# A change to a kernel

A Trainium2 kernel in raw Bass. Each change is traced through the code before it is run; then its result is given, and at the end why.

## The inputs

From the reference program:

~~~python
kernel_name = 'mk_vit_tower_cls_d1_tok_img1024_r4_2eb281'
~~~

The reference program's inputs, by name, type and shape:

~~~text
x: float32 [16, 3, 256, 256]
cls_tok: float32 [1, 1, 256]
L0_attn_in_proj_w: float32 [768, 256]
L0_attn_in_proj_b: float32 [768]
L0_attn_out_w: float32 [256, 256]
L0_attn_out_b: float32 [256]
L0_ffn_w1: float32 [1024, 256]
L0_ffn_conv_w: float32 [1024, 1, 3]
L0_ffn_conv_b: float32 [1024]
L0_ffn_w2: float32 [256, 1024]
~~~

## The kernel

This version passes the check below. Parts that the changes do not touch are left out, as marked.

~~~python
from contextlib import ExitStack
import concourse.bass as bass
from concourse import mybir
ALU = mybir.AluOpType
ACT = mybir.ActivationFunctionType
AX = mybir.AxisListType.X
F32 = mybir.dt.float32
F16 = mybir.dt.float16
BF16 = mybir.dt.bfloat16
I32 = mybir.dt.int32
P = 128
B, CH, H, W = 16, 3, 256, 256
D = 256
S = H + 1
TOPK = 27
SCALE_SLOTS = ((), (), (0, 1), (2, 3), (4, 5, 6), (7,), (8,), (), (9, 10), (11, 12, 13), (14, 15), ())
TAKE_SLOTS = ((), (), (), (0, 1), (2, 3), (4, 5, 6), (7,), (), (8,), (9, 10), (11, 12, 13), (14, 15))
SILU_SLOTS = (6, 9)
TILE_SLOTS = tuple((2 * k, 2 * k + 1) for k in range(8)) + ((),)
TAIL_SILU = (5, 8)
GB = 4
GROUPS = B // GB
BLK = P // GB
ROWS = H // BLK
ROW9 = ROWS + 1
PAIRS = ROWS // 2
PADW = W + 2
SLOTS = 32
HEADS, HD = 16, 16
HEADS_HALF = HEADS // 2
FF = 1024
FT = FF // P
DT = D // P
HI_MASK = -4096
QGRID = 1.5 * 2.0 ** 11
RGRID = 1.5 * 2.0 ** 12
ROUND = 1.5 * 2.0 ** 23
TINY = 1e-36
EPS = 1e-5
C_IDENT, C_IOTA, C_MEAN, C_MEANC, C_ONES = 0, 128, 256, 384, 512
C_MASKH = 640
C_COL = C_MASKH + HEADS_HALF
K_NRGRID, K_TINY, K_ROWBASE, K_KEEP, K_FIRST, K_EPS = range(6)
C_WIDTH = C_COL + 6
# ... lines 45 to 54 left out
    c[:, C_ONES:C_ONES + P] = 1.0
    c[:, C_MASKH:C_MASKH + HEADS_HALF] = p[:, None] // HD == np.arange(HEADS_HALF)[None]
    c[:, C_COL + K_NRGRID] = -RGRID
    c[:, C_COL + K_TINY] = TINY
    c[:, C_COL + K_ROWBASE] = SLOTS * p + SLOTS - 1
    c[:, C_COL + K_KEEP] = p % SLOTS != SLOTS - 1
    c[:, C_COL + K_FIRST] = p % BLK == 0
    c[:, C_COL + K_EPS] = EPS
    return c
class Chain:
    def __init__(self, eng, sem, base=0, lag=0):
        self.eng, self.sem, self.base, self.lag, self.n = eng, sem, base, lag, 0
    def __call__(self, ins):
        self.n += 1
        ins.then_inc(self.sem, 1)
        if self.n > self.lag:
            self.eng.wait_ge(self.sem, self.base + self.n - self.lag)
    def all(self):
        self.eng.wait_ge(self.sem, self.base + self.n)
    def row(self, f):
        if f == 1:
            self.all()
def tower_kernel(nc, x, cls_tok, w_in, b_qk, b_v, w_out, b_out, w1, conv_w, conv_b, w2, const, out):
    U_STEPS = 60
    NORM_STEPS = 50
    G_STEPS = 40
    TILE_STEPS = 30
    QUANT_STEPS = FT
    IMG_IN = 16 * (CH + 2) * GB
    OUT_DONE = 16 * (GB + 1)
    with ExitStack() as ctx:
        def sb(name, shape, dt=F32):
            return ctx.enter_context(nc.sbuf_tensor(name, shape, dt))
        def sem(name):
            return ctx.enter_context(nc.semaphore(name))
        banks = [ctx.enter_context(nc.psum_tensor(f"bank{i}", [P, 512], F32)) for i in range(8)]
        cst = sb("cst", [P, C_WIDTH])
        ident = cst[:, C_IDENT:C_IDENT + P]
        iota = cst[:, C_IOTA:C_IOTA + P]
        ones = cst[:, C_ONES:C_ONES + P]
        mask_h = cst[:, C_MASKH:C_MASKH + HEADS_HALF]
        def col(k, n=P):
            return cst[0:n, C_COL + k:C_COL + k + 1]
        identb = sb("identb", [P, P], BF16)
        img = sb("img", [P, CH, ROWS + 2, PADW])
        h9 = sb("h9", [P, ROW9, D])
        ycls = sb("ycls", [P, 1, D])
        out9 = sb("out9", [P, ROW9, D])
# ... lines 103 to 125 left out
        def arena(name, words):
            mem, used = sb(name, [P, words]), [0]
            def take(n):
                used[0] += n
                assert used[0] <= words, (name, used)
                return mem[:, used[0] - n:used[0]]
            def again():
                used[0] = 0
            return take, again
        take, again = arena("arena1", 18 * CH * W)
        tmp = [[take(CH * W).rearrange("p (c w) -> p c w", c=CH) for _ in range(7)] for _ in range(2)]
# ... lines 137 to 147 left out
        qtokT = take(DT * P).rearrange("p (t n) -> p t n", t=DT)
        qT = take(DT * P).rearrange("p (t n) -> p t n", t=DT)
        onecls = take(P)
        kT = take(2 * DT * S).rearrange("p (f t n) -> p f t n", f=2, t=DT)
        V = take(2 * 2 * D).rearrange("p (f t n) -> p f t n", f=2, t=2)
        qbd = take(DT * HEADS_HALF * SLOTS).rearrange("p (t h q) -> p t h q", t=DT, q=SLOTS)
        attn = take(4 * S).rearrange("p (g n) -> p g n", g=4)
        attnT = take(2 * 2 * 2 * P).rearrange("p (f t n) -> p f t n", f=2, t=2)
        attnT2 = take(2 * 2 * P).rearrange("p (f n) -> p f n", f=2)
        ctxm = take(DT * HEADS_HALF * SLOTS).rearrange("p (t h q) -> p t h q", t=DT, q=SLOTS)
        ctxT = take(DT * P).rearrange("p (t n) -> p t n", t=DT)
        osel = qtokT.rearrange("p t n -> p (t n)")
        sm = take(4 * 4).rearrange("p (k g) -> p k g", k=4)
        again()
        f4 = take(FT * ROW9 * P).rearrange("p (t j b r) -> p t j b r", t=FT, j=ROW9, b=GB)
        def fq_tile(t):
            room = f4[:, t - 1, :, :, :].rearrange("p j b r -> p (j b r)") if t else xT.rearrange("p t b n -> p (t b n)")
            return room[:, 0:ROW9 * P // 2].bitcast(BF16)
        gpad = sb("gpad", [P, 4, S + 2])
        ydw = xT.rearrange("p t b n -> p (t b) n")
        clsT = sb("clsT", [P, DT])
        vcls = sb("vcls", [1, D])
        idle = sb("idle", [P, 48])
        rowB = sb("rowB", [P, GB, S])
        zq = sb("zq", [P, ROW9, D], BF16)
        fmax = zq[:, :, :].rearrange("p r d -> p (r d)").bitcast(F32).rearrange("p (j b r) -> p j b r", j=ROW9, b=GB)
        s2B = fmax
        zT = sb("zT", [P, DT, GB, S], BF16)
        def diagonal(t, k):
            if t < 4:
                room, first = win.rearrange("p t n -> p (t n)"), 0
            elif t < 7:
                room, first = onehotT.rearrange("p r n -> p (r n)"), 4
            else:
                room, first = wout.rearrange("p t n -> p (t n)"), 7
            at = (t - first) * 3 + k
            return room[:, at * P:(at + 1) * P]
        def y_row(j):
            return y8[:, j, :] if j < ROWS else ycls[:, 0, :]
        e_dram = nc.dram_tensor("e_dram", [P, ROWS], F32).ap()
        s_dram = nc.dram_tensor("s_dram", [P, ROWS], F32).ap()
        c_dram = nc.dram_tensor("c_dram", [P, 1], F32).ap()
        ec_dram = nc.dram_tensor("ec_dram", [1, 1], F32).ap()
        table_in = sem("table_in")
        const_in = sem("const_in")
        w1_in, w2_in = sem("w1_in"), sem("w2_in")
        img_in = sem("img_in")
        pads_zero = sem("pads_zero")
        vstep_u = sem("vstep_u"); vstep = sem("vstep"); vstep0 = sem("vstep0")
        maxsq = sem("maxsq"); squares2 = sem("squares2")
        gpad_zero = sem("gpad_zero")
        vnorm = sem("vnorm"); vtiles = sem("vtiles"); vquant = sem("vquant")
        h_saved = sem("h_saved")
        diagonals = sem("diagonals")
        conv_psum = sem("conv_psum"); conv_taken = sem("conv_taken")
        weights_in = sem("weights_in")
        vcls_psum = sem("vcls_psum"); sum2 = sem("sum2"); mean2 = sem("mean2")
        gy_ready = sem("gy_ready"); gx_ready = sem("gx_ready"); mags = sem("mags")
        edge_moved = sem("edge_moved")
        maxima = sem("maxima"); recips = sem("recips")
        quot = sem("quot"); qgrid = sem("qgrid")
        ratio = sem("ratio"); rgrid = sem("rgrid"); hisq = sem("hisq")
        resid = sem("resid"); residsq = sem("residsq")
        arg = sem("arg"); halfrecip = sem("halfrecip")
        root16 = sem("root16"); root16sq = sem("root16sq")
        rstep = sem("rstep"); rstepsq = sem("rstepsq")
        root_in = sem("root_in"); root_seed = sem("root_seed")
        wabs = sem("wabs"); wsum = sem("wsum")
        root2 = sem("root2")
        ctxT_ready = sem("ctxT_ready")
        d_ready = sem("d_ready"); squares = sem("squares")
        y_ready = sem("y_ready"); e_ready = sem("e_ready")
        e_out = sem("e_out"); erow_in = sem("erow_in")
        slots_ready = sem("slots_ready"); slots_out = sem("slots_out"); slot9_in = sem("slot9_in")
        onehot_ready = sem("onehot_ready")
        yT_psum = sem("yT_psum"); yT_taken = sem("yT_taken")
        clsT_psum = sem("clsT_psum"); clsT_taken = sem("clsT_taken")
        qtok_psum = sem("qtok_psum"); qtok_taken = sem("qtok_taken")
        mean_psum = sem("mean_psum")
        q_psum = sem("q_psum"); q_taken = sem("q_taken")
        ohT_psum = sem("ohT_psum"); ohT_taken = sem("ohT_taken")
        k_psum = sem("k_psum"); k_taken = sem("k_taken")
        v_psum = sem("v_psum"); v_taken = sem("v_taken")
        qbd_ready = sem("qbd_ready")
        score_psum = sem("score_psum"); score_max = sem("score_max")
        exps = sem("exps"); attn_ready = sem("attn_ready")
        attnT_psum = sem("attnT_psum"); attnT_taken = sem("attnT_taken")
        ctx_psum = sem("ctx_psum"); ctx_taken = sem("ctx_taken")
        osel_psum = sem("osel_psum"); osel_ready = sem("osel_ready")
        res_psum = sem("res_psum"); res_taken = sem("res_taken")
        zq_ready = sem("zq_ready"); zT_psum = sem("zT_psum"); zT_taken = sem("zT_taken")
        diag_ready = sem("diag_ready"); row_psum = sem("row_psum"); row_taken = sem("row_taken")
        g_psum = sem("g_psum")
# ... lines 241 to 247 left out
        def load_images(queue, g, batches=range(GB)):
            for b in batches:
                lo = b * BLK
                body = x[bass.ds((g * GB + b) * CH, CH), :, :].rearrange("c (p r) w -> p c r w", r=ROWS)
                for c in range(CH):
                    queue.dma_start(img[lo:lo + BLK, c, 1:ROWS + 1, 1:W + 1], body[:, c]).then_inc(img_in, 16)
# ... lines 254 to 259 left out
        def _(sp):
            def load_weights():
                sp.dma_start(win[:, :, :], w_in.rearrange("(t p) n -> p t n", p=P)).then_inc(weights_in, 16)
                sp.dma_start(wout[:, :, :], w_out.rearrange("(t p) n -> p t n", p=P)).then_inc(weights_in, 16)
            sp.dma_start(cst[:, :], const).then_inc(table_in, 16)
            sp.dma_start(h9[:, ROWS, :], cls_tok[0:1, :].to_broadcast([P, D])).then_inc(const_in, 16)
            sp.wait_ge(pads_zero, 1)
            load_images(sp, 0, range(0, GB, 2))
            sp.dma_start(stage.rearrange("p (t n) -> p t n", t=DT),
                         w1.rearrange("(t p) n -> p t n", p=P)).then_inc(w1_in, 16)
            sp.dma_start(stage2.rearrange("p (t n) -> p t n", t=FT),
                         w2.rearrange("(t p) n -> p t n", p=P)).then_inc(w2_in, 16)
            load_weights()
            sp.dma_start(bin_col[:, :], b_qk).then_inc(const_in, 16)
            sp.dma_start(bv_row[:, :], b_v[0:1, :].to_broadcast([P, D])).then_inc(const_in, 16)
            sp.dma_start(bo_row[:, :], b_out[0:1, :].to_broadcast([P, D])).then_inc(const_in, 16)
            sp.dma_start(cw[:, :, :], conv_w).then_inc(const_in, 16)
            sp.dma_start(cb[:, :], conv_b).then_inc(const_in, 16)
            def group(g, first=False, last=False):
                if not last:
                    sp.wait_ge(gx_ready, g * (2 * PAIRS) + 2 * PAIRS)
                    load_images(sp, g + 1)
                if not first:
                    sp.wait_ge(f_ready, g * GB)
                    load_weights()
                if first:
                    sp.wait_ge(e_ready, 1)
                    sp.dma_start(ec_dram, e9[0:1, ROWS:ROW9]).then_inc(e_out, 16)
                    sp.wait_ge(e_out, 16)
                    sp.dma_start(topk[:, 0, 0:1], ec_dram.to_broadcast([GB, 1])).then_inc(erow_in, 16)
                sp.wait_ge(e_ready, g + 1)
                sp.dma_start(e_dram, e9[:, 0:ROWS]).then_inc(e_out, 16)
                sp.wait_ge(e_out, g * 16 + 32)
                sp.dma_start(topk[:, 0, 1:S], e_dram.rearrange("(b r) j -> b (r j)", b=GB)).then_inc(erow_in, 16)
                if not first:
                    store(g - 1)
                sp.wait_ge(slots_ready, g + 1)
                sp.dma_start(s_dram.rearrange("(b r) j -> b (r j)", b=GB), topk[:, 4, 1:S]).then_inc(slots_out, 16)
                if not first:
                    sp.wait_ge(out_done, g * OUT_DONE)
                sp.dma_start(c_dram.rearrange("(b r) o -> b (r o)", b=GB), clsslot[:, :]).then_inc(slots_out, 16)
                sp.wait_ge(slots_out, g * 32 + 32)
                sp.dma_start(slot9[:, 0:ROWS], s_dram).then_inc(slot9_in, 16)
                sp.dma_start(slot9[:, ROWS:ROW9], c_dram).then_inc(slot9_in, 16)
            def store(g):
                sp.wait_ge(out_ready, g + 1)
                for b in range(GB):
                    sp.dma_start(out[bass.ds(g * GB + b, 1), 1:S, :].rearrange("o (p r) d -> (o p) r d", r=ROWS),
                                 out9[b * BLK:(b + 1) * BLK, 0:ROWS, :]).then_inc(out_done, 16)
                sp.dma_start(out[bass.ds(g * GB, GB), 0, :], out9[0:P:BLK, ROWS, :]).then_inc(out_done, 16)
            group(0, first=True)
            with sp.Fori(1, GROUPS - 1) as g:
                group(g)
            group(GROUPS - 1, last=True)
            store(GROUPS - 1)
            sp.wait_ge(out_done, GROUPS * OUT_DONE)
        @block.gpsimd
        def _(pool):
            for edge_col in (0, PADW - 1):
                nc.gpsimd.memset(img[:, :, :, edge_col:edge_col + 1], 0.0)
            for edge_line in (0, ROWS + 1):
                ins = nc.gpsimd.memset(img[:, :, edge_line, 1:W + 1], 0.0)
            ins.then_inc(pads_zero, 1)
        @block.vector
        def _(dve):
            v = nc.vector
            settled = [0]
            def settle():
                settled[0] += 1
                v.memset(idle[:, settled[0]:settled[0] + 1], 0.0)
            def bc(a, n):
                return a.unsqueeze(2).to_broadcast([a.shape[0], a.shape[1], n])
            def hi(out_, in_):
                return v.tensor_scalar(out_.bitcast(I32), in_.bitcast(I32), HI_MASK, None, ALU.bitwise_and)
            def tt(o, a, b, op):
                return v.tensor_tensor(o, a, b, op)
            def stt(o, a, s, b, op0, op1):
                return v.scalar_tensor_tensor(out=o, in0=a, scalar=s, in1=b, op0=op0, op1=op1)
            def ordered_sum(step, rows, src, width, o, ready=None):
                a, b2, c2, d2 = (red[:, 0:rows, k0:k0 + n] for k0, n in ((0, 16), (16, 8), (24, 4), (28, 2)))
                if width == 16:
                    step(v.tensor_reduce(a[:, :, 0:16], src.rearrange("p r (k l) -> p r l k", l=16), AX, ALU.add))
                    f = a.rearrange("p r (m s l) -> p r m s l", m=2, s=2)
                    for m in range(2):
                        step(tt(b2[:, :, 4 * m:4 * m + 4], f[:, :, m, 0, :], f[:, :, m, 1, :], ALU.add))
                    step(tt(c2[:, :, 0:4], b2[:, :, 0:4], b2[:, :, 4:8], ALU.add))
                else:
                    step(v.tensor_reduce(a[:, :, 0:8], src.rearrange("p r (w k) -> p r w k", k=32), AX, ALU.add))
                    step(tt(c2[:, :, 0:4], a[:, :, 0:4], a[:, :, 4:8], ALU.add))
                step(tt(d2[:, :, 0:2], c2[:, :, 0:4:2], c2[:, :, 1:4:2], ALU.add))
                ins = tt(o.unsqueeze(2), d2[:, :, 0:1], d2[:, :, 1:2], ALU.add)
                if ready is None:
                    step(ins)
                else:
                    ins.then_inc(ready, 1)
            def exact_root(step, val, o, n_root, ready=None):
                rows = val.shape[1]
                r, hr, sh, sl, t = (small[:, k, 0:rows] for k in range(8, 13))
                dve.wait_ge(root_seed, n_root)
                step(v.reciprocal(hr, o))
                step(v.tensor_scalar(hr, hr, 0.5, None, ALU.mult))
                step(hi(sh, o))
                step(tt(sl, o, sh, ALU.subtract))
                step(tt(t, sh, sh, ALU.mult))
                step(tt(r, val, t, ALU.subtract))
                step(stt(t, sh, 2.0, sl, ALU.mult, ALU.mult))
                step(tt(r, r, t, ALU.subtract))
                step(tt(t, sl, sl, ALU.mult))
                step(tt(r, r, t, ALU.subtract))
                step(tt(r, r, hr, ALU.mult))
                ins = tt(o, o, r, ALU.add)
                if ready is None:
                    step(ins)
                else:
                    ins.then_inc(ready, 1)
            def rows_of(rows):
                return [a[:, 0:rows, :] for a in ln]
            def norm_mean(step, rows):
                mean = small[:, 0, 0:rows]
                ordered_sum(step, rows, h9[:, 0:rows, :], 16, mean)
                step(v.tensor_scalar(mean, mean, -1.0 / D, None, ALU.mult))
            def norm_variance(step, rows, n_root):
                d, q, qh, ql = rows_of(rows)
                mean, var = small[:, 0, 0:rows], small[:, 1, 0:rows]
                for j in range(rows):
                    v.tensor_scalar(d[:, j, :], h9[:, j, :], mean[:, j:j + 1], None, ALU.add).then_inc(d_ready, 1)
                dve.wait_ge(squares, n_root)
                ordered_sum(step, rows, q, 8, var)
                v.tensor_scalar(var, var, 1.0 / D, EPS, ALU.mult, ALU.add).then_inc(root_in, 1)
            def norm_rows(step, rows, n_root, before_y=None):
                d, q, qh, ql = rows_of(rows)
                mean, var, sd, rsd, sdh, sdl, ssq, nrsd = (small[:, k, 0:rows] for k in range(8))
                def rows_stt(o, a, s, b, op1):
                    for j in range(rows):
                        ins = stt(o[:, j, :], a[:, j, :], s[:, j:j + 1], b[:, j, :], ALU.mult, op1)
                    step(ins)
                exact_root(step, var, sd, n_root)
                step(v.reciprocal(rsd, sd))
                step(v.tensor_scalar(nrsd, rsd, -1.0, None, ALU.mult))
                step(hi(sdh, sd))
                step(tt(sdl, sd, sdh, ALU.subtract))
                for j in range(rows):
                    ins = v.tensor_scalar(q[:, j, :], d[:, j, :], rsd[:, j:j + 1], None, ALU.mult)
# ... lines 403 to 415 left out
                exact_root(step, ssq, e9[:, 0:rows], n_root + 1, e_ready)
            def px(row, w):
                return img[:, :, bass.ds(row, 1), w:w + W].rearrange("p c o w -> p c (o w)")
            def edge_row(o, row):
                return stt(o, px(row, 1), 2.0, px(row, 0), ALU.mult, ALU.add)
            def magnitude_rows(g, i, slot):
                n2 = (g * PAIRS + i) * 2
                u = Chain(dve, vstep_u, (g * PAIRS + i) * U_STEPS, lag=1)
                F = range(2)
                for f in F:
                    u(edge_row(edge[:, 2 + f], 2 * i + f + 2))
                for f in F:
                    gy = tmp[f][1]
                    u(tt(gy, px(2 * i + f, 2), edge[:, 2 + f], ALU.subtract))
                for f in F:
                    gy = tmp[f][1]
                    u(tt(gy, edge[:, f], gy, ALU.add))
                for f in F:
                    gy = tmp[f][1]
                    u.row(f)
                    tt(gy, gy, px(2 * i + f + 2, 2), ALU.subtract).then_inc(gy_ready, 1)
                slot(-2)
                for f in F:
                    u(stt(tmp[f][0], px(2 * i + f + 1, 2), 2.0, px(2 * i + f, 0), ALU.mult, ALU.subtract))
                for f in F:
                    u(stt(tmp[f][2], px(2 * i + f + 1, 0), -2.0, px(2 * i + f, 2), ALU.mult, ALU.add))
                slot(-1)
                for f in F:
                    u(tt(tmp[f][2], tmp[f][2], px(2 * i + f + 2, 0), ALU.subtract))
                for f in F:
                    u(tt(tmp[f][0], tmp[f][0], tmp[f][2], ALU.add))
                for f in F:
                    u.row(f)
                    tt(tmp[f][0], tmp[f][0], px(2 * i + f + 2, 2), ALU.add).then_inc(gx_ready, 1)
                slot(0)
                for f in F:
                    a, b, mx = tmp[f][0:3]
                    dve.wait_ge(mags, n2 + f + 1)
                    tt(mx, a, b, ALU.max).then_inc(maxima, 1)
                for f in F:
                    a, b, mx, mn = tmp[f][0:4]
                    u(tt(mn, a, b, ALU.min))
                for f in F:
                    mx, mn, mh = tmp[f][2:5]
                    dve.wait_ge(maxima, n2 + f + 1)
                    u(hi(mh, mx))
                for f in F:
                    mx, mn, mh, ml = tmp[f][2:6]
                    u(tt(ml, mx, mh, ALU.subtract))
                slot(1)
                for f in F:
                    a, b, mx, mn, mh, ml, t = tmp[f]
                    dve.wait_ge(recips, n2 + f + 1)
                    u(tt(b, mx, t, ALU.mult))
                for f in F:
                    a, b, mx, mn, mh, ml, t = tmp[f]
                    u(stt(a, b, -2.0, t, ALU.add, ALU.mult))
                for f in F:
                    a, b, mx, mn, mh, ml, t = tmp[f]
                    u.row(f)
                    tt(b, mn, a, ALU.mult).then_inc(quot, 1)
                slot(2)
                for f in F:
                    a, b, mx, mn, mh, ml, t = tmp[f]
                    dve.wait_ge(qgrid, n2 + f + 1)
                    u(stt(t, b, -QGRID, mh, ALU.add, ALU.mult))
                for f in F:
                    a, b, mx, mn, mh, ml, t = tmp[f]
                    u(tt(t, mn, t, ALU.subtract))
                for f in F:
                    a, b, mx, mn, mh, ml, t = tmp[f]
                    u(stt(ml, b, -QGRID, ml, ALU.add, ALU.mult))
                for f in F:
                    a, b, mx, mn, mh, ml, t = tmp[f]
                    u(tt(t, t, ml, ALU.subtract))
                for f in F:
                    a, b, mx, mn, mh, ml, t = tmp[f]
                    u(tt(t, t, a, ALU.mult))
                for f in F:
                    a, b, mx, mn, mh, ml, t = tmp[f]
                    u.row(f)
                    stt(b, b, -QGRID, t, ALU.add, ALU.subtract).then_inc(ratio, 1)
                slot(3)
                for f in F:
                    a, b, mx, uu = tmp[f][0:4]
                    dve.wait_ge(rgrid, n2 + f + 1)
                    stt(a, uu, -RGRID, b, ALU.add, ALU.subtract).then_inc(resid, 1)
                for f in F:
                    a, b, mx, uu, hsq, lsq, t = tmp[f]
                    dve.wait_ge(resid, n2 + f + 1)
                    u(stt(t, uu, -RGRID, a, ALU.add, ALU.mult))
                slot(4)
                for f in F:
                    a, b, mx, uu, hsq, lsq, t = tmp[f]
                    dve.wait_ge(residsq, n2 + f + 1)
                    u(stt(t, t, -2.0, lsq, ALU.mult, ALU.add))
                for f in F:
                    a, b, mx, uu, hsq, lsq, t = tmp[f]
                    u.row(f)
                    stt(b, hsq, 1.0, t, ALU.add, ALU.add).then_inc(arg, 1)
                slot(5)
                for f in F:
                    rsq, b, mx, y0 = tmp[f][0:4]
                    dve.wait_ge(halfrecip, n2 + f + 1)
                    stt(sh16[:, f], b, 2.0, y0, ALU.mult, ALU.mult).then_inc(root16, 1)
                slot(6)
                for f in F:
                    rsq, b = tmp[f][0:2]
                    dve.wait_ge(root16sq, n2 + f + 1)
                    u(tt(rsq, b, rsq, ALU.subtract))
                for f in F:
                    rsq, b, mx, y0, x1 = tmp[f][0:5]
                    u(tt(x1, rsq, y0, ALU.mult))
                for f in F:
                    x1, s1 = tmp[f][4:6]
                    u(tt(s1, sh16[:, f], x1, ALU.add))
                for f in F:
                    s1, xp = tmp[f][5:7]
                    u.row(f)
                    tt(xp, s1, sh16[:, f], ALU.subtract).then_inc(rstep, 1)
                for f in F:
                    x1, s1, xp = tmp[f][4:7]
                    dve.wait_ge(rstep, n2 + f + 1)
                    u(stt(x1, sh16[:, f], 2.0, xp, ALU.mult, ALU.mult))
                for f in F:
                    rsq, x1 = tmp[f][0], tmp[f][4]
                    u(tt(rsq, rsq, x1, ALU.subtract))
                slot(7)
                for f in F:
                    rsq, xsq = tmp[f][0:2]
                    dve.wait_ge(rstepsq, n2 + f + 1)
                    u(tt(rsq, rsq, xsq, ALU.subtract))
                for f in F:
                    rsq, b, mx, y0 = tmp[f][0:4]
                    u(tt(rsq, rsq, y0, ALU.mult))
                for f in F:
                    rsq, s1 = tmp[f][0], tmp[f][5]
                    u(tt(rsq, s1, rsq, ALU.add))
                for f in F:
                    rsq, b, mx = tmp[f][0:3]
                    u(tt(rsq, mx, rsq, ALU.mult))
                slot(8)
                for f in F:
                    rsq, t = tmp[f][0], tmp[f][6]
                    u(tt(t[:, 0, :], rsq[:, 0, :], rsq[:, 1, :], ALU.add))
                for f in F:
                    rsq, t = tmp[f][0], tmp[f][6]
                    u(tt(h9[:, bass.ds(2 * i + f, 1), :].rearrange("p o w -> p (o w)"), t[:, 0, :], rsq[:, 2, :], ALU.add))
                u.all()
                dve.wait_ge(edge_moved, n2 + 2)
                settle()
                assert u.n == U_STEPS, u.n
            def ffn_tiles(w, gf, j, k):
                if k == 0:
                    dve.wait_ge(row_taken, gf * 3 + 3)
                conv, scale = TILE_SLOTS[k - 1] if k > 0 else (), TILE_SLOTS[k]
                nt = (gf * GB + 2 * j) * FT
                for tap in (0, 2):
                    for i in conv:
                        t = i % FT
                        yd, gp = (ydw, ydw_odd)[i // FT][:, t, :], gpad[:, i % 4, tap:tap + S]
                        if tap == 0:
                            dve.wait_ge(mid_ready, 2 * j * FT + i + 1)
                            w(stt(yd, gp, cw[:, t, tap:tap + 1], yd, ALU.mult, ALU.add))
                            if len(conv) == 1:
                                w.all()
                        else:
                            if t == FT - 1:
                                w.all()
                            ins = stt(yd, gp, cw[:, t, tap:tap + 1], yd, ALU.mult, ALU.add)
                            if t == FT - 1:
# ... lines 587 to 589 left out
                for i in scale:
# ... lines 591 to 593 left out
                    tt(gpad[:, i % 4, 1:S + 1], (A0, A1, B0, B1)[i % 4][:, 0:S],
                       rowB[:, bass.ds(2 * j + i // FT, 1), :].rearrange("p o n -> p (o n)"), ALU.mult).then_inc(gd_ready, 1)
            def ffn_scale(gf, j, k):
                if k == 0:
                    dve.wait_ge(row_taken, gf * 3 + 3)
                nt = (gf * GB + 2 * j) * FT
                for i in SCALE_SLOTS[k + 2]:
                    if i >= 4:
                        dve.wait_ge(conv_psum, nt + i - 3)
                    dve.wait_ge(g_psum, nt + i + 1)
                    tt(gpad[:, i % 4, 1:S + 1], (A0, A1, B0, B1)[i % 4][:, 0:S],
                       rowB[:, bass.ds(2 * j + i // FT, 1), :].rearrange("p o n -> p (o n)"), ALU.mult).then_inc(gd_ready, 1)
            def hidden_maxima(gf, b):
                dve.wait_ge(f_ready, gf * GB + b + 1)
                return v.tensor_reduce(fmax[:, :, bass.ds(b, 1), :].rearrange("p j o r -> p j (o r)"),
                                       f4[:, :, :, bass.ds(b, 1), :].rearrange("p t j o r -> p j (o r) t"), AX, ALU.max,
                                       apply_absolute_value=True)
            def ffn_quantize(step, gf, batches, meanwhile_1, meanwhile_2):
                am, sc, dq = small2[:, 0, :], small2[:, 1, :], small2[:, 2, :]
                for b in batches:
                    ins = hidden_maxima(gf, b)
                ins.then_inc(fmax_ready, 1)
                meanwhile_1()
                for k in range(3):
                    dve.wait_ge(fmaxT_psum, gf * 3 + k + 1)
                    bank = (T0, T1, C0)[k]
                    nr = (4, 4, 1)[k]
                    v.tensor_reduce(am[:, 4 * k:4 * k + nr], bank[:, 0:nr * P].rearrange("p (r n) -> p r n", n=P),
                                    AX, ALU.max).then_inc(fmaxT_taken, 1)
                dve.wait_ge(fmaxT_taken, gf * 3 + 3)
                step(v.tensor_scalar(am, am, 1e-5, None, ALU.max))
                step(v.reciprocal(sc, am))
                step(v.tensor_scalar(sc, sc, 127.0, None, ALU.mult))
                step(v.tensor_scalar(dq, am, alpha[:, 1:2], None, ALU.mult))
                tt(onehot[:, :, :], ident.unsqueeze(1).to_broadcast([P, ROW9, P]), bc(sc, P), ALU.mult).then_inc(diag2_ready, 1)
                meanwhile_2()
                dve.wait_ge(row2_taken, gf * 3 + 3)
                u = Chain(dve, vquant, gf * QUANT_STEPS, lag=1)
                f3 = f4.rearrange("p t j b r -> p t (j b r)")
                for t in range(FT + 1):
                    if t < FT:
                        u(tt(f3[:, t, :], f3[:, t, :], s2B.rearrange("p j b r -> p (j b r)"), ALU.mult))
                    else:
                        u.all()
                    if t > 0:
                        if t > 1:
                            dve.wait_ge(fq_ready, gf * FT + t - 1)
                        v.tensor_scalar(fq_tile(t - 1), f3[:, t - 1, :], ROUND, ROUND,
                                        ALU.add, ALU.subtract).then_inc(fq_ready, 1)
                assert u.n == QUANT_STEPS, u.n
            def ffn_result(step, gf):
                dq = small2[:, 2, :]
                for k in range(5):
                    dve.wait_ge(o_psum, gf * 5 + k + 1)
                    r0, r1 = 2 * k, min(2 * k + 2, ROW9)
                    for r in range(r0, r1):
                        ins = stt(out9[:, r, :], (A0, A1, C0, C1, B0)[k][:, (r - r0) * D:(r - r0 + 1) * D],
                                  dq[:, r:r + 1], out9[:, r, :], ALU.mult, ALU.add)
                    ins.then_inc(o_taken, 1)
                dve.wait_ge(o_taken, gf * 5 + 5)
                v.memset(small[:, 15, 0:1], 0.0).then_inc(out_ready, 1)
                dve.wait_ge(out_ready, gf + 1)
                settle()
# ... lines 657 to 685 left out
            def selected_tokens(step, g):
                dve.wait_ge(qtok_psum, g + 1)
                v.tensor_copy(qtokT, C0[:, 0:DT * P].rearrange("p (t n) -> p t n", t=DT)).then_inc(qtok_taken, 1)
            def values(step, g, b):
                dve.wait_ge(v_psum, g * GB + b + 1)
                tt(V[:, b % 2], B0[:, :].rearrange("p (t n) -> p t n", t=2),
                   bv_row[:, :].unsqueeze(1).to_broadcast([P, 2, D]), ALU.add).then_inc(v_taken, 1)
            def queries(step, g, b):
                if b == 0:
                    dve.wait_ge(q_taken, g * 2 + 2)
                else:
                    dve.wait_ge(score_psum, (g * GB + b) * 4)
                for t in range(DT):
                    ins = tt(qbd[:, t, :, :],
                             qT[:, t, b * SLOTS:(b + 1) * SLOTS].unsqueeze(1).to_broadcast([P, HEADS_HALF, SLOTS]),
                             bc(mask_h, SLOTS), ALU.mult)
                ins.then_inc(qbd_ready, 1)
# ... lines 703 to 709 left out
            def attention_weights(step, g, b):
                nb = g * GB + b
                dve.wait_ge(exps, nb * 4 + 4)
                step(v.reciprocal(sm[:, 3, :], sm[:, 2, :]))
                for hg in range(4):
                    v.tensor_scalar(attn[:, hg, :], attn[:, hg, :], sm[:, 3, hg:hg + 1], None, ALU.mult).then_inc(attn_ready, 1)
# ... lines 716 to 725 left out
            def attend(step, g):
                dve.wait_ge(osel_psum, g + 1)
                step(stt(osel, A0[:, 0:D], col(K_KEEP), bo_row[:, :], ALU.mult, ALU.add))
                dve.wait_ge(mean_psum, g + 1)
                stt(osel, A1[:, 0:D], 1.0 / S, osel, ALU.mult, ALU.add).then_inc(osel_ready, 1)
                for k in range(5):
                    dve.wait_ge(res_psum, g * 5 + k + 1)
                    r0, r1 = 2 * k, min(2 * k + 2, ROW9)
                    tt(out9[:, r0:r1, :], (A1, B0, B1, C0, C1)[k][:, 0:(r1 - r0) * D].rearrange("p (r n) -> p r n", n=D),
                       out9[:, r0:r1, :], ALU.add).then_inc(res_taken, 1)
                z = ln[0]
                total, nmean, sq, rms, rstd, am, sc, dq = (token[:, k, :] for k in range(8))
                dve.wait_ge(sum2, g + 1)
                v.tensor_scalar(nmean, total, -1.0 / D, None, ALU.mult).then_inc(mean2, 1)
                dve.wait_ge(mean2, g + 1)
                for row in range(ROW9):
                    ins = v.tensor_scalar(z[:, row, :], out9[:, row, :], nmean[:, row:row + 1], None, ALU.add)
                step(ins)
                step(v.tensor_reduce(am, z, AX, ALU.max, apply_absolute_value=True))
                dve.wait_ge(root2, g + 1)
                step(v.reciprocal(rstd, rms))
                step(tt(am, am, rstd, ALU.mult))
                step(v.tensor_scalar(am, am, 1e-5, None, ALU.max))
                step(v.reciprocal(sc, am))
                step(stt(sc, sc, 127.0, rstd, ALU.mult, ALU.mult))
                step(v.tensor_scalar(dq, am, alpha[:, 0:1], None, ALU.mult))
                for row in range(ROW9):
                    ins = v.tensor_scalar(z[:, row, :], z[:, row, :], sc[:, row:row + 1], ROUND, ALU.mult, ALU.add)
                step(ins)
                v.tensor_scalar(zq[:, :, :], z, ROUND, None, ALU.subtract).then_inc(zq_ready, 1)
                tt(diag[:, :, :], ident.unsqueeze(1).to_broadcast([P, ROW9, P]), bc(dq, P), ALU.mult).then_inc(diag_ready, 1)
                dve.wait_ge(zq_ready, g + 1)
            def norm_tokens(step, g, rows, before_y=None):
                norm_rows(step, rows, g * 2 + 1, before_y)
                dve.wait_ge(e_ready, g + 1)
            def first_rows(step, g):
                dve.wait_ge(img_in, g * IMG_IN + IMG_IN)
                for f in range(2):
                    step(edge_row(edge[:, f], f))
                settle()
            def slots_0(step, g):
                def slot(k):
                    if k == -2:
                        select(step, g)
                    if k == -1:
                        values(step, g, 0)
                        slots_to_onehots(step, g)
                    if k == 0: selected_tokens(step, g)
                    if k == 1: queries(step, g, 0)
                    if k == 2: score_maxima(step, g, 0)
                    if k == 3:
                        attention_weights(step, g, 0)
                        values(step, g, 1)
                        queries(step, g, 1)
                    if k == 6: context(step, g, 0)
                    if k == 7: score_maxima(step, g, 1)
                    if k == 8:
                        attention_weights(step, g, 1)
                        values(step, g, 2)
                        queries(step, g, 2)
                        dve.wait_ge(h_saved, g + 1)
                return slot
            def slots_1(step, g):
                def slot(k):
                    if k == -1: context(step, g, 1)
                    if k == 1: score_maxima(step, g, 2)
                    if k == 2:
                        attention_weights(step, g, 2)
                        values(step, g, 3)
                        queries(step, g, 3)
                    if k == 4: context(step, g, 2)
                    if k == 5: score_maxima(step, g, 3)
                    if k == 7: attention_weights(step, g, 3)
                    if k == 8: context(step, g, 3)
                return slot
            norm_step = Chain(dve, vnorm)
            first_rows(norm_step, 0)
            with dve.Fori(0, PAIRS) as i:
                magnitude_rows(0, i, lambda k: None)
            step = Chain(dve, vstep0)
            dve.wait_ge(table_in, 16)
            dve.wait_ge(const_in, 16 * 6)
            step(v.tensor_copy(identb[:, :], ident))
            step(v.tensor_scalar(bo_row[:, :], bo_row[:, :], col(K_KEEP), None, ALU.mult))
            step(v.memset(ones_row, 1.0))
            for k, (raw, width, dst) in enumerate(((stage, FF, w1q), (stage2, D, w2q))):
                dve.wait_ge((w1_in, w2_in)[k], 16)
                v.tensor_reduce(alpha[:, k:k + 1], raw, AX, ALU.add, apply_absolute_value=True).then_inc(wabs, 1)
            for k, (raw, dst) in enumerate(((stage, w1q), (stage2, w2q))):
                a = alpha[:, k:k + 1]
                dve.wait_ge(wsum, k + 1)
                step(v.tensor_scalar(a, (C0, C1)[k][:, 0:1], 1.0 / (FF * D), 1e-5, ALU.mult, ALU.max))
                step(v.reciprocal(small[:, 0, 0:1], a))
                step(v.tensor_scalar(raw, raw, small[:, 0, 0:1], ROUND, ALU.mult, ALU.add))
                step(v.tensor_scalar(raw, raw, ROUND, -1.0, ALU.subtract, ALU.max))
                step(v.tensor_scalar(dst.rearrange("p t n -> p (t n)"), raw, 1.0, None, ALU.min))
            step(v.tensor_scalar(alpha[:, :], alpha[:, :], 1.0 / 127.0, None, ALU.mult))
            v.memset(gpad[:, :, :], 0.0).then_inc(gpad_zero, 1)
            dve.wait_ge(gpad_zero, 1)
            norm_mean(norm_step, ROW9)
            norm_variance(norm_step, ROW9, 1)
            norm_tokens(norm_step, 0, ROW9)
            dve.wait_ge(vcls_psum, 1)
            norm_step(tt(vcls[:, :], C0[0:1, 0:D], bv_row[0:1, :], ALU.add))
            settle()
            assert norm_step.n == NORM_STEPS + 1, norm_step.n
            with dve.Fori(1, GROUPS) as g:
                gl = g - 1
                norm_step = Chain(dve, vnorm, g * NORM_STEPS + 1)
                step = Chain(dve, vstep, gl * G_STEPS)
                first_rows(norm_step, g)
                magnitude_rows(g, 0, slots_0(step, gl))
                magnitude_rows(g, 1, slots_1(step, gl))
                attend(step, gl)
                settle()
                with dve.Fori(0, 2) as j:
                    magnitude_rows(g, 2 + j, lambda k: ffn_scale(gl, j, k))
                ffn_quantize(step, gl, range(GB), lambda: norm_mean(norm_step, ROWS),
                             lambda: norm_variance(norm_step, ROWS, g * 2 + 1))
                norm_tokens(norm_step, g, ROWS, lambda: dve.wait_ge(o_psum, gl * 5 + 5))
                ffn_result(step, gl)
                assert (norm_step.n, step.n) == (NORM_STEPS, G_STEPS), (norm_step.n, step.n)
            gl = GROUPS - 1
            step = Chain(dve, vstep, gl * G_STEPS)
            values(step, gl, 0)
            select(step, gl)
            slots_to_onehots(step, gl)
            selected_tokens(step, gl)
            queries(step, gl, 0)
            for b in range(GB):
                score_maxima(step, gl, b)
                if b < GB - 1:
                    values(step, gl, b + 1)
                    queries(step, gl, b + 1)
                attention_weights(step, gl, b)
                context(step, gl, b)
            dve.wait_ge(h_saved, gl + 1)
            attend(step, gl)
            settle()
            with dve.Fori(0, 2) as j:
                w = Chain(dve, vtiles, j * TILE_STEPS, lag=1)
# ... lines 867 to 870 left out
                settle()
            ffn_quantize(step, gl, range(1, GB, 2), lambda: None, lambda: None)
            ffn_result(step, gl)
        @block.scalar
        def _(act):
# ... lines 876 to 888 left out
            def magnitude_rows(g, i, slot):
                n2 = (g * PAIRS + i) * 2
                F = range(2)
                for f in F:
                    b = tmp[f][1]
                    act.wait_ge(gy_ready, n2 + f + 1)
                    s.activation(b, b, ACT.Abs)
                for f in F:
# ... lines 897 to 899 left out
                for f in F:
                    a = tmp[f][0]
                    act.wait_ge(gx_ready, n2 + f + 1)
                    s.activation(a, a, ACT.Abs).then_inc(mags, 1)
                slot(0)
                for f in F:
                    mx, t = tmp[f][2], tmp[f][6]
                    act.wait_ge(maxima, n2 + f + 1)
                    s.activation(t, mx, ACT.Square).then_inc(maxsq, 1)
                for f in F:
                    t = tmp[f][6]
                    act.wait_ge(maxsq, n2 + f + 1)
                    s.activation(t, t, ACT.Abs_reciprocal_sqrt, bias=col(K_TINY)).then_inc(recips, 1)
                slot(1)
                for f in F:
                    b = tmp[f][1]
                    act.wait_ge(quot, n2 + f + 1)
                    s.activation(b, b, ACT.Copy, bias=QGRID, scale=-1.0).then_inc(qgrid, 1)
                slot(2)
                for f in F:
                    b, uu = tmp[f][1], tmp[f][3]
                    act.wait_ge(ratio, n2 + f + 1)
                    s.activation(uu, b, ACT.Copy, bias=RGRID).then_inc(rgrid, 1)
                for f in F:
                    uu, hsq = tmp[f][3:5]
                    act.wait_ge(rgrid, n2 + f + 1)
                    s.activation(hsq, uu, ACT.Square, bias=col(K_NRGRID)).then_inc(hisq, 1)
                for f in F:
                    a, lsq = tmp[f][0], tmp[f][5]
                    act.wait_ge(resid, n2 + f + 1)
                    s.activation(lsq, a, ACT.Square).then_inc(residsq, 1)
                slot(3)
                slot(4)
                for f in F:
                    b, y0 = tmp[f][1], tmp[f][3]
                    act.wait_ge(arg, n2 + f + 1)
                    s.activation(y0, b, ACT.Abs_reciprocal_sqrt, scale=4.0).then_inc(halfrecip, 1)
                slot(5)
                for f in F:
                    rsq = tmp[f][0]
                    act.wait_ge(root16, n2 + f + 1)
                    s.activation(rsq, sh16[:, f], ACT.Square).then_inc(root16sq, 1)
                slot(6)
                for f in F:
                    xsq, xp = tmp[f][1], tmp[f][6]
                    act.wait_ge(rstep, n2 + f + 1)
                    s.activation(xsq, xp, ACT.Square).then_inc(rstepsq, 1)
                slot(7)
                slot(8)
                slot(9)
            def silu(gf, b, half, yd=ydw):
                fb = f4[:, :, :, bass.ds(b, 1), :].rearrange("p t j o r -> p t j (o r)")
                s.activation(fb[:, :, 0:ROWS, :], yd[:, :, 1:S].rearrange("p t (r j) -> p t j r", j=ROWS), ACT.Silu)
                s.activation(fb[:, :, ROWS, :], yd[:, :, 0:1].to_broadcast([P, FT, BLK]), ACT.Silu).then_inc(f_ready, 1)
# ... lines 954 to 1001 left out
            def queries(g):
                for t in range(DT):
                    act.wait_ge(q_psum, g + 1)
                    s.activation(qT[:, t, :], C1[:, t * P:(t + 1) * P], ACT.Identity,
                                 bias=bin_col[:, t:t + 1]).then_inc(q_taken, 1)
                for k in range(3):
                    nr = (4, 4, 1)[k]
                    act.wait_ge(ohT_psum, g * 3 + k + 1)
                    s.activation(onehotT[:, 4 * k:4 * k + nr, :],
                                 (T0, T1, B1)[k][:, 0:nr * P].rearrange("p (r n) -> p r n", n=P),
                                 ACT.Copy).then_inc(ohT_taken, 1)
# ... lines 1013 to 1030 left out
            def save_tokens(g):
                act.wait_ge(slot9_in, g * 32 + 32)
                s.activation(out9[:, :, :], h9[:, :, :], ACT.Copy).then_inc(h_saved, 1)
            def attend(g):
                total, nmean, sq, rms = (token[:, k, :] for k in range(4))
                for k in range(5):
                    act.wait_ge(res_taken, g * 5 + k + 1)
                    for row in range(2 * k, min(2 * k + 2, ROW9)):
                        ins = s.activation(ln[1][:, row, :], out9[:, row, :], ACT.Copy, accum_out=total[:, row:row + 1])
                ins.then_inc(sum2, 1)
                act.wait_ge(mean2, g + 1)
                for row in range(ROW9):
                    ins = s.activation(ln[2][:, row, :], out9[:, row, :], ACT.Square, bias=nmean[:, row:row + 1],
                                       accum_out=sq[:, row:row + 1])
                ins.then_inc(squares2, 1)
                act.wait_ge(squares2, g + 1)
# ... lines 1047 to 1068 left out
            def slots_0(g):
                def slot(k):
                    if k == -2: keys(g, 0)
                    if k == 0: queries(g)
                    if k == 2: exponentials(g, 0)
                    if k == 3: keys(g, 1)
                    if k == 4: weights_transposed(g, 0)
                    if k == 6: save_tokens(g)
                    if k == 7: exponentials(g, 1)
                    if k == 8:
                        weights_transposed(g, 1)
                        keys(g, 2)
                return slot
            def slots_1(g):
                def slot(k):
                    if k == 1: exponentials(g, 2)
                    if k == 2: weights_transposed(g, 2)
                    if k == 3: keys(g, 3)
                    if k == 6: exponentials(g, 3)
                    if k == 8: weights_transposed(g, 3)
                return slot
# ... lines 1090 to 1092 left out
            with act.Fori(0, PAIRS) as i:
                magnitude_rows(0, i, lambda k: None)
            act.wait_ge(const_in, 16 * 6)
            norm_squares(lambda j: ln[0][:, j, :], d_ready, 0, ROW9)
            norm_roots(0, ROW9)
            for t in range(DT):
                act.wait_ge(clsT_psum, t + 1)
                s.activation(clsT[:, t:t + 1], (A0, A1)[t][:, 0:1], ACT.Copy).then_inc(clsT_taken, 1)
            tokens_transposed(0)
            with act.Fori(1, GROUPS) as g:
                gl = g - 1
                magnitude_rows(g, 0, slots_0(gl))
# ... lines 1105 to 1107 left out
                with act.Fori(0, 2) as j:
                    magnitude_rows(g, 2 + j, lambda k: ffn_take(gl, j, k))
                norm_squares(lambda j: ln[0][:, j, :], d_ready, g, ROWS)
                ffn_scales(gl)
                norm_roots(g, ROWS)
                tokens_transposed(g)
            gl = GROUPS - 1
            keys(gl, 0)
            queries(gl)
# ... lines 1117 to 1129 left out
        def _(pe):
# ... lines 1131 to 1308 left out
            transposed(0)
            with pe.Fori(1, GROUPS) as g:
                attention(g - 1)
                feed_forward(g - 1, convolve=True)
                transposed(g, g * 5)
            attention(GROUPS - 1)
            feed_forward(GROUPS - 1, convolve=False)
def build(nc, arrays):
    def inp(name, shape):
        return nc.dram_tensor(name, shape, F32, kind="ExternalInput").ap()
    args = [inp(n, a.shape) for n, a in arrays.items()]
    out = nc.dram_tensor("out", (B, S, D), F32, kind="ExternalOutput").ap()
    tower_kernel(nc, *args, out)
# ... lines 1322 to 1326 left out
    def lay(a, shape=None, t=False):
        a = np.asarray(a)
        a = a.T if t else a.reshape(shape)
        return np.ascontiguousarray(a)
# ... lines 1331 to 1349 left out
~~~

## The check

Each version is built for the chip and then run in the instruction-level simulator with its race detector on. The run must end, and the outputs must be finite and agree with the reference within bounds. A version can fail by a data race, a semaphore race, a deadlock, NaN or inf, wrong values, a read of memory that it has not written, or a refusal by the build. The simulator fills memory that was never written with NaN and refuses most reads of bytes that still belong to an earlier tile.

## Change 1, to the kernel above

~~~diff
--- before.py
+++ after.py
@@ -75,7 +75,7 @@
         if f == 1:
             self.all()
 def tower_kernel(nc, x, cls_tok, w_in, b_qk, b_v, w_out, b_out, w1, conv_w, conv_b, w2, const, out):
-    U_STEPS = 60
+    U_STEPS = 54
     NORM_STEPS = 50
     G_STEPS = 40
     TILE_STEPS = 30
@@ -168,6 +168,7 @@
         clsT = sb("clsT", [P, DT])
         vcls = sb("vcls", [1, D])
         idle = sb("idle", [P, 48])
+        poolmark = sb("poolmark", [P, 2])
         rowB = sb("rowB", [P, GB, S])
         zq = sb("zq", [P, ROW9, D], BF16)
         fmax = zq[:, :, :].rearrange("p r d -> p (r d)").bitcast(F32).rearrange("p (j b r) -> p j b r", j=ROW9, b=GB)
@@ -214,6 +215,7 @@
         root_in = sem("root_in"); root_seed = sem("root_seed")
         wabs = sem("wabs"); wsum = sem("wsum")
         root2 = sem("root2")
+        hypots = sem("hypots"); row_sums = sem("row_sums"); half_sums = sem("half_sums")
         ctxT_ready = sem("ctxT_ready")
         d_ready = sem("d_ready"); squares = sem("squares")
         y_ready = sem("y_ready"); e_ready = sem("e_ready")
@@ -320,6 +322,19 @@
             for edge_line in (0, ROWS + 1):
                 ins = nc.gpsimd.memset(img[:, :, edge_line, 1:W + 1], 0.0)
             ins.then_inc(pads_zero, 1)
+            for f in range(2):
+                nc.gpsimd.memset(poolmark[:, f:f + 1], 0.0).then_inc(row_sums, 1)
+            n = 0
+            for g in range(GROUPS):
+                if g > 0:
+                    pool.wait_ge(h_saved, g)
+                for row in range(ROWS):
+                    hyp = tmp[row % 2][0]
+                    n += 1
+                    pool.wait_ge(hypots, n)
+                    nc.gpsimd.tensor_tensor(hyp[:, 0, :], hyp[:, 0, :], hyp[:, 1, :], ALU.add).then_inc(half_sums, 1)
+                    pool.wait_ge(half_sums, n)
+                    nc.gpsimd.tensor_tensor(h9[:, row, :], hyp[:, 0, :], hyp[:, 2, :], ALU.add).then_inc(row_sums, 1)
         @block.vector
         def _(dve):
             v = nc.vector
@@ -374,8 +389,9 @@
                     ins.then_inc(ready, 1)
             def rows_of(rows):
                 return [a[:, 0:rows, :] for a in ln]
-            def norm_mean(step, rows):
+            def norm_mean(step, rows, g):
                 mean = small[:, 0, 0:rows]
+                dve.wait_ge(row_sums, g * ROWS + ROWS + 2)
                 ordered_sum(step, rows, h9[:, 0:rows, :], 16, mean)
                 step(v.tensor_scalar(mean, mean, -1.0 / D, None, ALU.mult))
             def norm_variance(step, rows, n_root):
@@ -436,6 +452,7 @@
                     tt(gy, gy, px(2 * i + f + 2, 2), ALU.subtract).then_inc(gy_ready, 1)
                 slot(-2)
                 for f in F:
+                    dve.wait_ge(row_sums, n2 + f + 1)
                     u(stt(tmp[f][0], px(2 * i + f + 1, 2), 2.0, px(2 * i + f, 0), ALU.mult, ALU.subtract))
                 for f in F:
                     u(stt(tmp[f][2], px(2 * i + f + 1, 0), -2.0, px(2 * i + f, 2), ALU.mult, ALU.add))
@@ -553,14 +570,9 @@
                     u(tt(rsq, s1, rsq, ALU.add))
                 for f in F:
                     rsq, b, mx = tmp[f][0:3]
-                    u(tt(rsq, mx, rsq, ALU.mult))
+                    u.row(f)
+                    tt(rsq, mx, rsq, ALU.mult).then_inc(hypots, 1)
                 slot(8)
-                for f in F:
-                    rsq, t = tmp[f][0], tmp[f][6]
-                    u(tt(t[:, 0, :], rsq[:, 0, :], rsq[:, 1, :], ALU.add))
-                for f in F:
-                    rsq, t = tmp[f][0], tmp[f][6]
-                    u(tt(h9[:, bass.ds(2 * i + f, 1), :].rearrange("p o w -> p (o w)"), t[:, 0, :], rsq[:, 2, :], ALU.add))
                 u.all()
                 dve.wait_ge(edge_moved, n2 + 2)
                 settle()
@@ -783,7 +795,6 @@
                         attention_weights(step, g, 1)
                         values(step, g, 2)
                         queries(step, g, 2)
-                        dve.wait_ge(h_saved, g + 1)
                 return slot
             def slots_1(step, g):
                 def slot(k):
@@ -822,7 +833,7 @@
             step(v.tensor_scalar(alpha[:, :], alpha[:, :], 1.0 / 127.0, None, ALU.mult))
             v.memset(gpad[:, :, :], 0.0).then_inc(gpad_zero, 1)
             dve.wait_ge(gpad_zero, 1)
-            norm_mean(norm_step, ROW9)
+            norm_mean(norm_step, ROW9, 0)
             norm_variance(norm_step, ROW9, 1)
             norm_tokens(norm_step, 0, ROW9)
             dve.wait_ge(vcls_psum, 1)
@@ -840,7 +851,7 @@
                 settle()
                 with dve.Fori(0, 2) as j:
                     magnitude_rows(g, 2 + j, lambda k: ffn_scale(gl, j, k))
-                ffn_quantize(step, gl, range(GB), lambda: norm_mean(norm_step, ROWS),
+                ffn_quantize(step, gl, range(GB), lambda: norm_mean(norm_step, ROWS, g),
                              lambda: norm_variance(norm_step, ROWS, g * 2 + 1))
                 norm_tokens(norm_step, g, ROWS, lambda: dve.wait_ge(o_psum, gl * 5 + 5))
                 ffn_result(step, gl)
~~~

### Trace

**1. The diff in order.**
- `U_STEPS` goes from 60 to 54.
- `poolmark` is added, [P, 2] fp32.
- Semaphores `hypots`, `row_sums` and `half_sums` are added.
- GpSimd gets two memsets that increment `row_sums`, then 32 row steps. Each reads and writes `tmp[row % 2][0]` and writes `h9[:, row, :]`.
- `norm_mean` takes `g` and waits on `row_sums`.
- In `magnitude_rows`, a `row_sums` wait precedes the first write of `tmp[f][0]`.
- The last multiply increments `hypots` instead of `vstep_u`, and the four channel sums leave VectorE.
- The VectorE wait on `h_saved` in slot 8 goes.
- Both `norm_mean` callers pass a group.

**2. Step count.** The removed `u(...)` calls are two multiplies, two adds into `t` and two adds into `h9`, six in all. 60 − 6 = 54, so the base `(g * PAIRS + i) * U_STEPS` and the assert agree.

**3. Is the multiply's input ready?** It reads `rsq` from `u(tt(rsq, s1, rsq, ALU.add))`. With lag 1, the f=1 add is followed by a wait covering the f=0 add. For f=1, `u.row(1)` calls `all()`. Both reads are ordered.

**4. Counts on GpSimd.** BLK = 32, ROWS = 8, PAIRS = 4.
- Row index R = 8g + row uses `n` = R + 1 and waits `hypots` ≥ R + 1. VectorE gives one increment per row, in the same order.
- The half sum gives `half_sums` = R + 1, and the second add waits for it. That is the completion wait between dependent Pool instructions.
- After row R, `row_sums` = 2 + R + 1.

**5. Reuse of `tmp[f][0]` by the next pair.** VectorE waits `row_sums` ≥ n2 + f + 1.
- First trip: 1 and 2, supplied by the memsets.
- i=1, f=0, g=0: needs 3, which is row 0 done, the last user of `tmp[0][0]`. f=1 needs 4, row 1 done.
- Last trip: g=3, i=3, n2 = 30, needs 31 and 32, which are rows 28 and 29.

The lag of two rows matches the two buffers. `tmp[f][1]` is written before this wait, but GpSimd never touches it. The reuse inside `magnitude_rows` is closed.

**6. `h9` and the lost `h_saved` wait.** GpSimd waits `h_saved` ≥ g before row 0 of group g. `save_tokens(g-1)` copies `h9` and raises it to g. Earlier VectorE reads of `h9` precede the `hypots` increment. Could this deadlock? Pair 1 of group g needs row 8g summed, which needs `h_saved` = g. ScalarE issues that copy in slot 6 of pair 0, before its pair 1 work. No cycle appears in the printed waits.

**7. `norm_mean`.** Group 0 waits 10 = 2 + 8 and group 3 waits 34 = 2 + 32. These are all of the rows. `h9` row 8 comes from the `const_in` DMA. The reads are ordered, and so is everything later in the norm.

**8. Operand legality.** The GpSimd adds are fp32, [128, 256], all in SBUF, with no PSUM operand. `poolmark` costs 8 bytes. Nothing is refused here.

**9. Who else writes the bytes of `tmp[f][0]`?** The removed adds ended with `u.all()`, so every consumer of `tmp` was finished when `magnitude_rows` returned. Now `u.all()` waits only on `vstep_u`, which does not include the GpSimd reads. After `magnitude_rows(g, 1, ...)` comes `attend(step, gl)`. It writes `z = ln[0]`, while ScalarE writes `ln[1]` and `ln[2]`. The question is whether `ln` shares bytes with `tmp`. Its allocation is in left-out lines 137 to 147, so the address has to be derived.

**10. Where can `ln` lie?** It holds four buffers (`d, q, qh, ql = rows_of(rows)`) of at least [P, 9, 256], that is 4 × 2304 = 9216 words.
- It cannot share with `f4`: `norm_variance` writes `ln[0]` in `meanwhile_2()`, while the quantize loop afterwards still reads `f4`.
- Could it be separate? Printed words: cst 654, identb 64, img 7740, h9 2304, ycls 256, out9 2304, arena1 13824, second arena at least 9216, gpad 1036, clsT/vcls/idle 306, rowB 1028, zq 1152, zT 1028. These make 40912.
- `xT` (at least 2056), `win` for four fp32 diagonal sets (1536), `onehotT` (1152), `wout` (512), the two bias rows (512) and the bf16 weights (2048) bring about 48700.
- The Trainium skill's SBUF page gives about 208 KiB usable, 53248 words. Adding 9216 gives about 57900, over the limit by about 18 KiB, before `onehot`.

The element types of the hidden names are inferred, but the margin is about 18 KiB. The remaining home is `arena1`, whose allocator returns `again` for exactly such reuse. `tmp` takes 14 × 768 = 10752 of its 13824 words. Only 3072 are outside `tmp`, so `ln` must lie mostly over `tmp`. From the front, `ln[0]` is words 0 to 2303, over `tmp[0][0]` (0 to 767). `ln[2]` is 4608 to 6911, over `tmp[1][0]` (5376 to 6143).

**11. Does anything order those accesses?** Take g=1, i=1: rows R = 10 and 11. GpSimd waits `hypots` ≥ 11 and 12, adds in place in `tmp[0][0]` and `tmp[1][0]`, and raises `row_sums` to 13 and 14. VectorE's last wait was `row_sums` ≥ 12 at n2 + 2, meaning only rows up to 9. Then slot 8 runs `context`, and `attend` waits `osel_psum`, `mean_psum`, `res_psum`, `sum2` and `mean2`. These are signals of TensorE, ScalarE and VectorE. All consumers of `row_sums` are added by the diff: `norm_mean` and the start of the next pair's x gradient. `half_sums` is awaited only by GpSimd. Therefore no path leads from GpSimd's reads of rows 10 and 11 to the `ln` writes in `attend`. The engines are independent processors with separate streams, as the Trainium skill's architecture page says, so elapsed time is no ordering.

**12. Remaining places.** `ffn_quantize` reaches `ln` only after `norm_mean`'s full wait. The final `attend` follows a norm that awaited 34, so it is safe. Only the `attend` inside the group loop is exposed. The finite data would probably come out right in time, since the attention chain is long, but the race detector looks at ordering.

**13. Weighing.** Counts, the handover of `h9` and deadlock all close. The single fault is the unordered pair: GpSimd on `tmp[f][0]` for rows 2 and 3 of a group, against `ln` writes in `attend`. It rests on `ln` overlaying `tmp`, derived from space and liveness. The forecast is a data race.

Verdict before the run: it fails with a data race (chance of passing: 13 in 100).

### Result

The version failed with a data race.

~~~text
RaceCondition: Single-core race (core 0)
WRITE(arena1) without proper synchronization with prior op READ(arena1) which is Pool instruction #33, but this WRITE is only synchronized with Pool instructions through #31.
Prior Instruction I-386 :  PL TensorTensor wait:S[half_sums]>=11 out=[dt.float32@h9_set+512:[[2304, 128], [1, 256]]] in=[dt.float32@arena1_set:[[13824, 128], [1, 256]], dt.float32@arena1_set+512:[[13824, 128], [1, 256]]] op=AluOpType.add  update:S[row_sums]++1
Current Instruction I-1954 : DVE TensorScalarPtr wait:S[mean2]>=R[DVE_DVE___fori_1032_i_snap_1035] out=[dt.float32@arena1_set:[[13824, 128], [1, 256]]] in=[dt.float32@out9_set:[[2304, 128], [1, 256]], dt.float32@token_set+9:[[72, 128], [1, 1]]] op0=AluOpType.add reverse0=False op1=AluOpType.bypass reverse1=False apply_transpose=False is_tensor_scalar_addr=False is_scalar_tensor_tensor=False is_tensor_tensor_scan=False negate_second_output=False 
~~~

## Trying a fix

Step 11 found this fault. The Pool read with `half_sums` >= 11 and output `h9_set+512` is row 10 (g=1, row 2). The DVE write to `arena1_set`, waiting on `mean2`, is the `z` write in `attend`. Before it, VectorE must await `row_sums` through row 8g + 3: 2 + 8g + 4.

~~~diff
--- before.py
+++ after.py
@@ -848,4 +848,5 @@
                 magnitude_rows(g, 0, slots_0(step, gl))
                 magnitude_rows(g, 1, slots_1(step, gl))
+                dve.wait_ge(row_sums, g * ROWS + 2 * 2 + 2)
                 attend(step, gl)
                 settle()
~~~

For g=1 the new wait is 14, the count after row 11, so both Pool adds on both buffers precede `z`. ScalarE's `ln[1]` and `ln[2]` writes follow through `res_taken` and `mean2`. The awaited rows need only `hypots` already issued and the `h_saved` count already required in pair 1, so no cycle appears. The remaining risk is a hidden fault from the removed `h_saved` wait on `out9`, though later `exps` waits should order that copy. A pass is likely. Chance of passing: 88 in 100.

The patched version passed the check.

The run confirms that the wait closes the race and that no second fault appears; the patched version was not run on a chip. It cures the fault and keeps the adds on GpSimd. It gives up the overlap of rows 2 and 3 with the first `osel` steps of `attend`, which do not touch `ln`. The forecast's ordering of `out9` through `exps` leans on left-out lines of `exponentials`. No other printed place needs mending.

## Why change 1 failed

The deciding rule is in the code and the message: a write needs an order, by a wait of its own or through a chain of other waits, after the other engine's last read of those bytes, under whatever name they are written. In the passing kernel VectorE did these adds itself as `u(...)` steps, so the closing `u.all()` covered them. The Trainium skill's architecture page calls unsynced access a real hazard, so a chip is exposed. Whether its timing ever loses the race is not run.

The trace in hindsight. The forecast was right, by the real cause. Step 11 decided it, and the patched version, which adds only the missing wait, bears it out. Step 10 supplied the overlap by a space and liveness argument over left-out allocations. Its totals recount to 40912, 48728 and 57944 words, and the message confirms `ln[0]` at offset 0 of `arena1`. The place of `ln[2]` over `tmp[1][0]` stays inferred. Steps 6 and 12 also lean on partly left-out functions, and step 12's remark that the data would come out right is not run. The patched version settles the deadlock doubt of step 6 and the counts, for the simulator only.

To carry over. When work on a scratch buffer moves to another engine, find every later write of the same arena bytes under any name, and every later read of what the new engine writes. Check that each is ordered after the new engine's accesses that it conflicts with, directly or through other waits, and do not stop at the next reuse under the old name.
